# A change to a kernel

A Trainium2 kernel in raw Bass. Each change is traced through the code before it is run; then its result is given, and at the end why.

## The inputs

From the reference program:

~~~python
kernel_name = 'mk_conv_preact_d1_conv_nchw64_8447ec'
_drawn_inputs = setup_inputs
def setup_inputs(seed: int = 0):
    np.random.seed(seed)
    _w = jnp.asarray
    def _rec_inputs():
        import jax
        import jax.numpy as jnp
        _gk = jax.random.key(seed)
        x = -0.0009438 + 1 * jax.random.normal(jax.random.fold_in(_gk, 1), (2, 64, 96, 96), jnp.float32)
        return x
    x = _rec_inputs()
    def _L0_conv_setup():
        import jax, jax.numpy as jnp
        import numpy as np
        C = 64
        def conv1x1(x, w, b):
            return jnp.einsum('bchw,oc->bohw', x, w) + b[None, :, None, None]
        key = jax.random.key(seed)
        ks = jax.random.split(key, 7)
        B, H, W = (2, 96, 96)
        s = 1.0 / np.sqrt(C)
        return {'frame': jax.random.normal(ks[0], (B, C, H, W), dtype=jnp.float32), 'theta_w': jax.random.uniform(ks[1], (C, C), jnp.float32, -s, s), 'theta_b': jax.random.uniform(ks[2], (C,), jnp.float32, -s, s), 'phi_w': jax.random.uniform(ks[3], (C, C), jnp.float32, -s, s), 'phi_b': jax.random.uniform(ks[4], (C,), jnp.float32, -s, s), 'W_w': jax.random.uniform(ks[5], (C, C), jnp.float32, -s, s), 'W_b': jax.random.uniform(ks[6], (C,), jnp.float32, -s, s)}
    _L0_conv_all = _L0_conv_setup()
    _L0_conv_in = {k: v for k, v in _L0_conv_all.items() if k in ('theta_w', 'theta_b', 'phi_w', 'phi_b', 'W_w', 'W_b', )}
    del _L0_conv_all
    return {
        "x": x,
        "L0_conv_theta_w": _L0_conv_in["theta_w"],
        "L0_conv_theta_b": _L0_conv_in["theta_b"],
        "L0_conv_phi_w": _L0_conv_in["phi_w"],
        "L0_conv_phi_b": _L0_conv_in["phi_b"],
        "L0_conv_W_w": _L0_conv_in["W_w"],
        "L0_conv_W_b": _L0_conv_in["W_b"],
    }
def setup_inputs(seed=0):
    import zlib
    import numpy as np
    out = dict(_drawn_inputs(seed))
    spreads = {}
    factors = {}
    for name, (base, spread) in spreads.items():
        noise = np.random.default_rng([zlib.crc32(name.encode()), seed]).standard_normal(out[name].shape)
        drawn = base * np.exp(spread * noise) if base else spread * noise
        out[name] = jnp.asarray(drawn.astype(out[name].dtype))
    for name, factor in factors.items():
        out[name] = (out[name] * factor).astype(out[name].dtype)
    return out
~~~

## The kernel

This version passes the check below.

~~~python
from contextlib import ExitStack
import concourse.bass as bass
from concourse import mybir
F32 = mybir.dt.float32
I32 = mybir.dt.int32
ACT = mybir.ActivationFunctionType
ALU = mybir.AluOpType
AX = mybir.AxisListType
NORM_GROUPS = 32
NORM_EPS = 1e-5
P = 128
HALF = 512
CHUNK = 2 * HALF
G = 3
RING = 3
SLOTS = 12
LOAD = 3
LOW_LAG = 10
UP_LAG = LOW_LAG + 1
ADD_LAG = UP_LAG + 1
PREPARE = 5
RSQRT_GUESS = 0x5F3759DF
NEWTON_STEPS = 3
def attention_kernel(nc, x, wide_weights, narrow_weights, out):
    B, C, N = x.shape
    NCH = N // CHUNK
    UNITS = NCH * G
    GROUPS = N // (P * G)
    TG = B * GROUPS
    GM = G * P
    SWAP = GROUPS - 1
    LAST = TG * NCH - 1
    TAIL = TG * NCH - LOW_LAG
    assert C * 2 == P and N % CHUNK == 0 and N % GM == 0 and B == 2
    assert UNITS % RING == 0
    with ExitStack() as ctx:
        def sb(name, shape, dt=F32):
            return ctx.enter_context(nc.sbuf_tensor(name, shape, dt))
        def sem(name):
            return ctx.enter_context(nc.semaphore(name))
        probs = sb("probs", [P, SLOTS, G, CHUNK])
        g = sb("g", [P, NCH, HALF])
        acc = sb("acc", [P, NCH, HALF])
        v_scaled = sb("v_scaled", [P, 2, NCH, G, C])
        y = sb("y", [P, 2, G, P])
        v = sb("v", [P, 2, G, C])
        x_group = sb("x_group", [P, 2, GM])
        stage = sb("stage", [P, HALF])
        wide_sb = sb("wide_sb", [P, P + 1])
        norm_mean_sb, W_b = wide_sb[:, 0:P], wide_sb[:, P:P + 1]
        narrow_sb = v_scaled[0:C, 1, :, :, :].rearrange("p j b c -> p (j b c)")[:, 0:3 * P + C + 1]
        phi2_sb, theta2_sb, theta_b_wide = (narrow_sb[:, i * P:(i + 1) * P] for i in range(3))
        W_T_sb, phi_b = narrow_sb[:, 3 * P:3 * P + C], narrow_sb[:, 3 * P + C:3 * P + C + 1]
        made_weights = sb("made_weights", [P, 3 * C + 1])
        A_T, WX_T, v_bias = (made_weights[:, i * C:(i + 1) * C] for i in range(3))
        y_b = made_weights[:, 3 * C:3 * C + 1]
        neg_max = sb("neg_max", [P, 2, UNITS])
        chunk_sum = sb("chunk_sum", [P, 2, UNITS])
        neg_max_all = sb("neg_max_all", [P, G])
        max_diff = sb("max_diff", [P, UNITS])
        correction = sb("correction", [P, UNITS])
        corrected_sum = sb("corrected_sum", [P, UNITS])
        total = sb("total", [P, G])
        inv_total = sb("inv_total", [P, G])
        factor = sb("factor", [P, NCH, G])
        bn = sb("bn", [P, NCH, 6])
        half_stat = sb("half_stat", [P, B, 2])
        mean = sb("mean", [P, B])
        rstd = sb("rstd", [P, B])
        spread = sb("spread", [P, 1])
        second = sb("second", [P, B])
        variance = sb("variance", [P, 1])
        shifted = sb("shifted", [P, 1], I32)
        guess = sb("guess", [P, 1], I32)
        y0 = sb("y0", [P, 1])
        newton = sb("newton", [P, 1])
        root_step = sb("root_step", [P, 1])
        table_load = sb("table_load", [P, 1])
        ring = ctx.enter_context(nc.psum_tensor("ring", [P, RING, CHUNK], F32))
        zbank = ctx.enter_context(nc.psum_tensor("zbank", [P, 2, HALF], F32))
        weights_loaded = sem("weights_loaded")
        x0_loaded = [sem(f"x0_loaded{k}") for k in range(NCH // LOAD)]
        x_group_loaded = [sem(f"x_group_loaded{k}") for k in range(2)]
        stage_loaded = sem("stage_loaded")
        acc_loaded = [sem(f"acc_loaded{j}") for j in range(NCH)]
        out_stored = [sem(f"out_stored{j}") for j in range(NCH)]
        table_ready = sem("table_ready")
        weights_full = sem("weights_full")
        weights_made = sem("weights_made")
        bn_taken = sem("bn_taken")
        half_stat_made = sem("half_stat_made")
        second_made = sem("second_made")
        mean_full = sem("mean_full")
        mean_made = sem("mean_made")
        variance_full = sem("variance_full")
        variance_read = sem("variance_read")
        rstd_made = sem("rstd_made")
        stat_step = sem("stat_step")
        g0_ready = sem("g0_ready")
        g_ready = sem("g_ready")
        group0_ready = sem("group0_ready")
        group_ready = sem("group_ready")
        y_full = sem("y_full")
        v_full = sem("v_full")
        yv_read = sem("yv_read")
        scores_made = sem("scores_made")
        max_taken = sem("max_taken")
        probs_made = sem("probs_made")
        dve_step = sem("dve_step")
        diff_made = sem("diff_made")
        correction_made = sem("correction_made")
        factor_made = sem("factor_made")
        v_made = sem("v_made")
        z_done = sem("z_done")
        added = sem("added")
        x_halves = x.rearrange("b c (j h n) -> b h c j n", h=2, n=HALF)
        out_halves = out.rearrange("b c (j h n) -> b h c j n", h=2, n=HALF)
        V_PIECES = ((0, 1), (1, 3), (3, NCH))
        v_piece_at = {j0: i for i, (j0, _) in enumerate(V_PIECES)}
        LINKS = 4
        def place(c):
            return c // NCH, c % NCH
        def z_place(c):
            if c < TAIL:
                return zbank[:, c % 2, :]
            at = (c - TAIL) % (2 * RING)
            return ring[:, at // 2, at % 2 * HALF:(at % 2 + 1) * HALF]
        def turns(turn):
            for t in range(TG + 1):
                turn(t)
        block = ctx.enter_context(nc.Block())
        @block.sync
        def _(sp):
            for k in range(NCH // LOAD):
                js = slice(k * LOAD, (k + 1) * LOAD)
                sp.dma_start(acc[0:C, js, :], x_halves[0, 0, :, js, :]).then_inc(x0_loaded[k], 16)
            def load_group(batch, t, parity):
                m0 = (t - batch * GROUPS) * GM
                for h in range(2):
                    sp.dma_start(x_group[h * C:(h + 1) * C, parity, :],
                                 x[batch, :, bass.ds(m0, GM)]).then_inc(x_group_loaded[parity], 16)
            load_group(0, 0, 0)
            load_group(0, 1, 1)
            def load_stage(n):
                for h in range(2):
                    sp.dma_start(stage[h * C:(h + 1) * C, :], x_halves[1, h, :, n % NCH, :]
                                 ).then_inc(stage_loaded, 16)
            def store(c):
                group, j = place(c)
                sp.wait_ge(added, c + 1)
                for h in range(2):
                    sp.dma_start(out_halves[group // GROUPS, h, :, j, :],
                                 acc[h * C:(h + 1) * C, j, :]).then_inc(out_stored[j], 16)
            def reload(c):
                j = c % NCH
                sp.wait_ge(out_stored[j], 32)
                for h in range(2):
                    sp.dma_start(acc[h * C:(h + 1) * C, j, :], x_halves[1, h, :, j, :]).then_inc(acc_loaded[j], 16)
            def turn(t):
                if t + 2 < TG:
                    sp.wait_ge(v_full, t + 1)
                    sp.wait_ge(y_full, t + 1)
                    load_group((t + 2) // GROUPS, t + 2, t % 2)
                if t == SWAP - 1:
                    for n in range(NCH + 1):
                        if n:
                            sp.wait_ge(bn_taken, NCH + n)
                        load_stage(n)
                if t == SWAP:
                    for n in range(NCH + 1, 2 * NCH):
                        sp.wait_ge(g_ready, n - 1)
                        load_stage(n)
                for j in range(NCH):
                    if GROUPS <= t < GROUPS + 2:
                        c = NCH * t + j - ADD_LAG
                        if c // NCH == SWAP:
                            store(c)
                        if c >= 1 and (c - 1) // NCH == SWAP:
                            reload(c - 1)
            turns(turn)
            for c in range(LAST - NCH + 1, LAST + 1):
                store(c)
            for j in range(NCH):
                sp.wait_ge(out_stored[j], 32 * B)
        @block.tensor
        def _(pe):
            def scores(t, k):
                j, b = k // G, k % G
                if UNITS * t + k >= RING:
                    pe.wait_ge(probs_made, UNITS * t + k - RING + 1)
                if b == 0:
                    if t % GROUPS == 0:
                        if t == 0 and j == 0:
                            pe.wait_ge(g0_ready, 1)
                        else:
                            pe.wait_ge(g_ready, (NCH if t else 0) + j)
                    if t == 0 and j == 0:
                        pe.wait_ge(yv_read, 2)
                    if j == PREPARE + 1 and t < TG - 1:
                        pe.wait_ge(yv_read, 2 * t + 4)
                    if t == SWAP and j == 1:
                        pe.wait_ge(mean_made, 2)
                    if t == SWAP and j == 2:
                        pe.wait_ge(variance_read, 2)
                for r in range(2):
                    rows = slice(r * C, (r + 1) * C)
                    for half in range(2):
                        last = nc.tensor.matmul(
                            ring[half * C:(half + 1) * C, b, r * HALF:(r + 1) * HALF],
                            y[rows, t % 2, b, half * C:(half + 1) * C], g[rows, j, :], start=True, stop=True)
                last.then_inc(scores_made, 1)
            def second_product(row, c, b, first, final):
                group, j = place(c)
                rows = slice(row * C, (row + 1) * C)
                for h in range(2):
                    last = nc.tensor.matmul(
                        z_place(c)[h * C:(h + 1) * C, :], v_scaled[rows, group % 2, j, b, :],
                        probs[rows, c % SLOTS, b, h * HALF:(h + 1) * HALF], start=first, stop=final)
                return last
            def second_products(t, j, between):
                low, up = NCH * t + j - LOW_LAG, NCH * t + j - UP_LAG
                has_low, has_up = 0 <= low <= LAST, up >= 0
                if has_low:
                    group, at = place(low)
                    if at in v_piece_at:
                        pe.wait_ge(v_made, len(V_PIECES) * group + v_piece_at[at] + 1)
                    if low >= 2 and t < TG:
                        pe.wait_ge(added, low - 1)
                    if t == TG:
                        n = low - TAIL
                        if n < 2 * RING:
                            pe.wait_ge(probs_made, UNITS * TG - RING + n // 2 + 1)
                        else:
                            pe.wait_ge(added, low - 2 * RING + 1)
                for b in range(G):
                    if has_low:
                        last = second_product(0, low, b, b == 0, False)
                    if has_up:
                        if b == 0:
                            pe.wait_ge(z_done, NCH * t + j - LOW_LAG)
                        last = second_product(1, up, b, False, b == G - 1)
                    if b == 0:
                        between()
                last.then_inc(z_done, 1)
            def make_yv(t):
                parity = t % 2
                if t:
                    pe.wait_ge(group_ready, t)
                else:
                    pe.wait_ge(group0_ready, 1)
                lower, upper = x_group[0:C, parity, :], x_group[C:P, parity, :]
                for b in range(G):
                    for half in range(2):
                        m0 = b * P + half * C
                        last_v = nc.tensor.matmul(ring[half * C:(half + 1) * C, 0, b * C:(b + 1) * C],
                                                  lower[:, m0:m0 + C], WX_T[0:C, :], start=True, stop=True)
                        if b == 0:
                            last_y = nc.tensor.matmul(ring[half * C:(half + 1) * C, 0, HALF:HALF + GM],
                                                      A_T[C:P, :], upper, start=True, stop=True)
                last_y.then_inc(y_full, 1)
                last_v.then_inc(v_full, 1)
            def mean_over_group(stat, slot):
                return nc.tensor.matmul(ring[:, slot, 0:1], norm_mean_sb, stat, start=True, stop=True)
            pe.wait_ge(weights_loaded, 32)
            nc.tensor.matmul(ring[:, 0, 0:C], phi2_sb, theta2_sb[:, 0:C], start=True, stop=True)
            nc.tensor.matmul(ring[:, 0, C:2 * C], theta2_sb, W_T_sb, start=True, stop=True)
            nc.tensor.matmul(ring[:, 0, 2 * C:3 * C], theta_b_wide, W_T_sb, start=True, stop=True)
            nc.tensor.matmul(ring[:, 0, 3 * C:3 * C + 1], theta2_sb, phi_b, start=True, stop=True
                             ).then_inc(weights_full, 1)
            pe.wait_ge(half_stat_made, 1)
            mean_over_group(half_stat[:, 0, 0:1], 1).then_inc(mean_full, 1)
            pe.wait_ge(second_made, 1)
            mean_over_group(second[:, 0:1], 2).then_inc(variance_full, 1)
            pe.wait_ge(weights_made, 1)
            make_yv(0)
            def turn(t):
                for j in range(NCH):
                    if t < TG:
                        for k in range(G * j, G * j + G):
                            scores(t, k)
                    def between():
                        if j == PREPARE and t < TG - 1 or t == SWAP and j < 2:
                            pe.wait_ge(probs_made, UNITS * t + G * j + 1)
                        if j == PREPARE and t < TG - 1:
                            make_yv(t + 1)
                        if t == SWAP and j == 0:
                            pe.wait_ge(half_stat_made, 2)
                            mean_over_group(half_stat[:, 1, 0:1], 0).then_inc(mean_full, 1)
                        if t == SWAP and j == 1:
                            pe.wait_ge(second_made, 2)
                            mean_over_group(second[:, 1:2], 0).then_inc(variance_full, 1)
                    if NCH * t + j >= LOW_LAG:
                        second_products(t, j, between)
                    else:
                        between()
            turns(turn)
            for j in range(NCH, NCH + UP_LAG - NCH):
                second_products(TG, j, lambda: None)
        @block.scalar
        def _(act):
            for k in range(NCH // LOAD):
                js = slice(k * LOAD, (k + 1) * LOAD)
                act.dma_start(acc[C:P, js, :], x_halves[0, 1, :, js, :]).then_inc(x0_loaded[k], 16)
            act.wait_ge(table_ready, 1)
            nc.scalar.activation(table_load[:, :], table_load[:, :], ACT.Exp)
            def turn(t):
                if t == TG:
                    return
                for j in range(NCH):
                    if NCH * t + j >= SLOTS:
                        act.wait_ge(z_done, NCH * t + j - SLOTS + UP_LAG - LOW_LAG + 1)
                    for b in range(G):
                        k = G * j + b
                        act.wait_ge(max_taken, UNITS * t + k + 1)
                        nc.scalar.activation(probs[:, (NCH * t + j) % SLOTS, b, :], ring[:, b, :], ACT.Exp,
                                             bias=neg_max[:, t % 2, k:k + 1],
                                             accum_out=chunk_sum[:, t % 2, k:k + 1]).then_inc(probs_made, 1)
                act.wait_ge(diff_made, t + 1)
                nc.scalar.activation(correction[:, :], max_diff[:, :], ACT.Exp).then_inc(correction_made, 1)
            turns(turn)
        @block.vector
        def _(dve):
            stat_steps = [0]
            def stat_link(ins):
                stat_steps[0] += 1
                ins.then_inc(stat_step, 1)
                dve.wait_ge(stat_step, stat_steps[0])
            def aggregate(batch):
                dve.wait_ge(bn_taken, NCH * (batch + 1))
                nc.vector.bn_aggr(half_stat[:, batch, :], bn[:, :, :].rearrange("p j s -> p (j s)")
                                  ).then_inc(half_stat_made, 1)
            def second_moment(batch, slot):
                dve.wait_ge(mean_full, batch + 1)
                nc.vector.tensor_copy(mean[:, batch:batch + 1], ring[:, slot, 0:1]).then_inc(mean_made, 1)
                dve.wait_ge(mean_made, batch + 1)
                stat_link(nc.vector.tensor_tensor(spread[:, :], half_stat[:, batch, 0:1], mean[:, batch:batch + 1],
                                                  ALU.subtract))
                nc.vector.scalar_tensor_tensor(second[:, batch:batch + 1], spread[:, :], spread[:, :],
                                               half_stat[:, batch, 1:2], ALU.mult, ALU.add).then_inc(second_made, 1)
            def inverse_root(batch, slot):
                dve.wait_ge(variance_full, batch + 1)
                nc.vector.tensor_scalar(variance[:, :], ring[:, slot, 0:1], NORM_EPS, None,
                                        ALU.add).then_inc(variance_read, 1)
                dve.wait_ge(variance_read, batch + 1)
                stat_link(nc.vector.tensor_scalar(shifted[:, :], variance[:, :].bitcast(I32), 1, None,
                                                  ALU.logical_shift_right))
                stat_link(nc.vector.tensor_scalar(guess[:, :], shifted[:, :], -1.0, float(RSQRT_GUESS),
                                                  ALU.mult, ALU.add))
                root = guess[:, :].bitcast(F32)
                for s in range(NEWTON_STEPS):
                    stat_link(nc.vector.scalar_tensor_tensor(y0[:, :], root, variance[:, :], root, ALU.mult, ALU.mult))
                    stat_link(nc.vector.tensor_scalar(newton[:, :], y0[:, :], -0.5, 1.5, ALU.mult, ALU.add))
                    if s < NEWTON_STEPS - 1:
                        stat_link(nc.vector.tensor_tensor(root_step[:, :], root, newton[:, :], ALU.mult))
                        root = root_step[:, :]
                nc.vector.tensor_tensor(rstd[:, batch:batch + 1], root, newton[:, :], ALU.mult).then_inc(rstd_made, 1)
            def take_yv(t):
                parity = (t + 1) % 2
                dve.wait_ge(y_full, t + 2)
                nc.vector.tensor_scalar(y[:, parity, :, :].rearrange("p b m -> p (b m)"), ring[:, 0, HALF:HALF + GM],
                                        y_b, None, ALU.add).then_inc(yv_read, 1)
                dve.wait_ge(v_full, t + 2)
                if t > 0:
                    dve.wait_ge(v_made, len(V_PIECES) * t)
                nc.vector.tensor_tensor(v[:, parity, :, :], ring[:, 0, 0:G * C].rearrange("p (b c) -> p b c", b=G),
                                        v_bias.unsqueeze(1).to_broadcast([P, G, C]), ALU.add).then_inc(yv_read, 1)
            def add_z(t, j):
                c = NCH * t + j - ADD_LAG
                group, at = place(c)
                dve.wait_ge(z_done, NCH * t + j - ADD_LAG + 2)
                if group >= GROUPS:
                    dve.wait_ge(acc_loaded[at], 32)
                if group % GROUPS == SWAP:
                    ins = nc.vector.scalar_tensor_tensor(acc[:, at, :], z_place(c), W_b, acc[:, at, :],
                                                         ALU.add, ALU.add)
                else:
                    ins = nc.vector.tensor_tensor(acc[:, at, :], z_place(c), acc[:, at, :], ALU.add)
                ins.then_inc(added, 1)
            def take_max(t, k):
                dve.wait_ge(scores_made, UNITS * t + k + 1)
                nc.vector.tensor_reduce(neg_max[:, t % 2, k:k + 1], ring[:, k % RING, :],
                                        AX.X, ALU.max, negate=True).then_inc(max_taken, 1)
            def join_maxima(t):
                dve.wait_ge(max_taken, UNITS * t + UNITS)
                chunk_max = neg_max[:, t % 2, :].rearrange("p (j b) -> p j b", b=G)
                nc.vector.tensor_reduce(neg_max_all[:, :], chunk_max.rearrange("p j b -> p b j"), AX.X, ALU.min
                                        ).then_inc(dve_step, 1)
                dve.wait_ge(dve_step, LINKS * t + 1)
                nc.vector.tensor_tensor(max_diff[:, :].rearrange("p (j b) -> p j b", b=G),
                                        neg_max_all[:, :].unsqueeze(1).to_broadcast([P, NCH, G]),
                                        chunk_max, ALU.subtract).then_inc(diff_made, 1)
            def join_sums(t, parity):
                dve.wait_ge(correction_made, t + 1)
                dve.wait_ge(probs_made, UNITS * t + UNITS)
                nc.vector.tensor_tensor(corrected_sum[:, :], chunk_sum[:, parity, :], correction[:, :], ALU.mult
                                        ).then_inc(dve_step, 1)
                dve.wait_ge(dve_step, LINKS * t + 2)
                nc.vector.tensor_reduce(total[:, :], corrected_sum[:, :].rearrange("p (j b) -> p b j", b=G),
                                        AX.X, ALU.add).then_inc(dve_step, 1)
                dve.wait_ge(dve_step, LINKS * t + 3)
                nc.vector.reciprocal(inv_total[:, :], total[:, :]).then_inc(dve_step, 1)
                dve.wait_ge(dve_step, LINKS * t + 4)
                nc.vector.tensor_tensor(factor[:, :, :], correction[:, :].rearrange("p (j b) -> p j b", b=G),
                                        inv_total[:, :].unsqueeze(1).to_broadcast([P, NCH, G]),
                                        ALU.mult).then_inc(factor_made, 1)
            def normalise(dst, src, batch):
                return nc.vector.tensor_scalar(dst, src, mean[:, batch:batch + 1], rstd[:, batch:batch + 1],
                                               ALU.subtract, ALU.mult)
            nc.vector.memset(table_load[:, :], 0.0).then_inc(table_ready, 1)
            for k in range(NCH // LOAD):
                if k == NCH // LOAD - 1:
                    dve.wait_ge(weights_full, 1)
                    nc.vector.tensor_copy(made_weights[:, :], ring[:, 0, 0:3 * C + 1]).then_inc(weights_made, 1)
                dve.wait_ge(x0_loaded[k], 32)
                for j in range(k * LOAD, (k + 1) * LOAD):
                    nc.vector.bn_stats(bn[:, j, :], acc[:, j, :]).then_inc(bn_taken, 1)
            aggregate(0)
            second_moment(0, 1)
            inverse_root(0, 2)
            dve.wait_ge(rstd_made, 1)
            dve.wait_ge(x_group_loaded[0], 32)
            normalise(x_group[:, 0, :], x_group[:, 0, :], 0).then_inc(group0_ready, 1)
            normalise(g[:, 0, :], acc[:, 0, :], 0).then_inc(g0_ready, 1)
            take_yv(-1)
            def turn(t):
                for j in range(NCH):
                    if NCH * t + j >= ADD_LAG:
                        add_z(t, j)
                    if t == TG:
                        if j == 0:
                            join_sums(TG - 1, (TG - 1) % 2)
                        continue
                    for k in range(G * j, G * j + G):
                        take_max(t, k)
                        if k == 0 and t:
                            join_sums(t - 1, (t - 1) % 2)
                    if j == NCH - 1:
                        join_maxima(t)
                    if j == PREPARE and t < TG - 1:
                        take_yv(t)
                    if t == SWAP - 1:
                        dve.wait_ge(stage_loaded, 32 * (j + 1))
                        nc.vector.bn_stats(bn[:, j, :], stage[:, :]).then_inc(bn_taken, 1)
                        if j == NCH - 1:
                            aggregate(1)
                    if t == SWAP and j == 0:
                        second_moment(1, 0)
                    if t == SWAP and j == 1:
                        inverse_root(1, 0)
            turns(turn)
            for j in range(NCH, NCH + ADD_LAG - NCH):
                add_z(TG, j)
        @block.gpsimd
        def _(pool):
            for dst, src in ((narrow_sb, narrow_weights), (wide_sb, wide_weights)):
                pool.dma_start(dst[:, :], src).then_inc(weights_loaded, 16)
            def normalise(dst, src, batch):
                return nc.gpsimd.tensor_scalar(dst, src, mean[:, batch:batch + 1], rstd[:, batch:batch + 1],
                                               ALU.subtract, ALU.mult)
            def normalise_group(t):
                parity = (t + 1) % 2
                pool.wait_ge(rstd_made, (t + 1) // GROUPS + 1)
                pool.wait_ge(x_group_loaded[parity], 32 * ((t + 1) // 2 + 1))
                group = x_group[:, parity, :]
                normalise(group, group, (t + 1) // GROUPS).then_inc(group_ready, 1)
            pool.wait_ge(rstd_made, 1)
            for j in range(1, NCH):
                normalise(g[:, j, :], acc[:, j, :], 0).then_inc(g_ready, 1)
            def turn(t):
                if t:
                    parity = (t - 1) % 2
                    pool.wait_ge(factor_made, t)
                    if t >= 2:
                        pool.wait_ge(z_done, NCH * t - 2 * NCH + 1)
                    for j0, j1 in V_PIECES:
                        nc.gpsimd.tensor_tensor(
                            v_scaled[:, parity, j0:j1, :, :],
                            v[:, parity, :, :].unsqueeze(1).to_broadcast([P, j1 - j0, G, C]),
                            factor[:, j0:j1, :].unsqueeze(3).to_broadcast([P, j1 - j0, G, C]),
                            ALU.mult).then_inc(v_made, 1)
                if t < TG - 1:
                    normalise_group(t)
                if t == SWAP:
                    for j in range(NCH):
                        n = NCH + j
                        pool.wait_ge(stage_loaded, 32 * (n + 1))
                        pool.wait_ge(scores_made, UNITS * SWAP + G * j + G)
                        normalise(g[:, j, :], stage[:, :], 1).then_inc(g_ready, 1)
            turns(turn)
def kernel(x, L0_conv_theta_w, L0_conv_theta_b, L0_conv_phi_w, L0_conv_phi_b, L0_conv_W_w, L0_conv_W_b):
    import numpy as np
    import concourse.bacc as bacc
    from concourse.bass_utils import run_bass_kernel_spmd as run
    x = np.asarray(x)
    B, C, H, W = x.shape
    channel = np.arange(2 * C) % C
    per_group = C // NORM_GROUPS
    same = channel[:, None] // per_group == channel[None, :] // per_group
    theta, phi, W_out, theta_b, phi_b, W_b = (np.asarray(a) for a in (
        L0_conv_theta_w, L0_conv_phi_w, L0_conv_W_w, L0_conv_theta_b, L0_conv_phi_b, L0_conv_W_b))
    norm_mean = np.where(same, np.float32(1 / (2 * per_group)), np.float32(0))
    arrays = {
        "x": np.ascontiguousarray(x.reshape(B, C, H * W)),
        "wide_weights": np.concatenate([norm_mean, np.tile(W_b, 2)[:, None]], axis=1),
        "narrow_weights": np.concatenate([np.tile(phi, (1, 2)), np.tile(theta, (1, 2)),
                                          np.tile(theta_b[:, None], (1, 2 * C)), W_out.T, phi_b[:, None]], axis=1),
    }
    nc = bacc.Bacc("TRN2", target_bir_lowering=False, num_devices=1)
    args = [nc.dram_tensor(name, a.shape, mybir.dt.from_np(a.dtype), kind="ExternalInput").ap()
            for name, a in arrays.items()]
    out = nc.dram_tensor("out", (B, C, H * W), F32, kind="ExternalOutput").ap()
    attention_kernel(nc, *args, out)
    result = run(nc, [arrays], core_ids=[0])
    return result.results[0]["out"].reshape(B, C, H, W)
~~~

## The check

Each version is built for the chip and then run in the instruction-level simulator with its race detector on. The run must end, and the outputs must be finite and agree with the reference within bounds. A version can fail by a data race, a semaphore race, a deadlock, NaN or inf, wrong values, a read of memory that it has not written, or a refusal by the build. The simulator fills memory that was never written with NaN and refuses most reads of bytes that still belong to an earlier tile.

## Change 1, to the kernel above

~~~diff
--- before.py
+++ after.py
@@ -17,6 +17,7 @@
 LOAD = 3
 LOW_LAG = 10
 UP_LAG = LOW_LAG + 1
+V_AT, V_STEP, Y_AT = 192, 192, 256
 ADD_LAG = UP_LAG + 1
 PREPARE = 5
 RSQRT_GUESS = 0x5F3759DF
@@ -28,6 +29,7 @@
     GROUPS = N // (P * G)
     TG = B * GROUPS
     GM = G * P
+    OWN = GM // 2
     SWAP = GROUPS - 1
     LAST = TG * NCH - 1
     TAIL = TG * NCH - LOW_LAG
@@ -42,7 +44,7 @@
         g = sb("g", [P, NCH, HALF])
         acc = sb("acc", [P, NCH, HALF])
         v_scaled = sb("v_scaled", [P, 2, NCH, G, C])
-        y = sb("y", [P, 2, G, P])
+        y = sb("y", [P, 2, GM])
         v = sb("v", [P, 2, G, C])
         x_group = sb("x_group", [P, 2, GM])
         stage = sb("stage", [P, HALF])
@@ -100,9 +102,10 @@
         g_ready = sem("g_ready")
         group0_ready = sem("group0_ready")
         group_ready = sem("group_ready")
-        y_full = sem("y_full")
-        v_full = sem("v_full")
+        row0_full = sem("row0_full")
+        row1_full = sem("row1_full")
         yv_read = sem("yv_read")
+        y_copied = [sem(f"y_copied{k}") for k in range(2)]
         scores_made = sem("scores_made")
         max_taken = sem("max_taken")
         probs_made = sem("probs_made")
@@ -141,6 +144,12 @@
                                  x[batch, :, bass.ds(m0, GM)]).then_inc(x_group_loaded[parity], 16)
             load_group(0, 0, 0)
             load_group(0, 1, 1)
+            def copy_y(t):
+                parity = t % 2
+                sp.wait_ge(yv_read, 2 * t + 1)
+                for h in range(2):
+                    own, other = slice(h * C, (h + 1) * C), slice((1 - h) * C, (2 - h) * C)
+                    sp.dma_start(y[other, parity, OWN:GM], y[own, parity, 0:OWN]).then_inc(y_copied[parity], 16)
             def load_stage(n):
                 for h in range(2):
                     sp.dma_start(stage[h * C:(h + 1) * C, :], x_halves[1, h, :, n % NCH, :]
@@ -157,9 +166,11 @@
                 for h in range(2):
                     sp.dma_start(acc[h * C:(h + 1) * C, j, :], x_halves[1, h, :, j, :]).then_inc(acc_loaded[j], 16)
             def turn(t):
+                if t < TG - 1:
+                    copy_y(t + 1)
                 if t + 2 < TG:
-                    sp.wait_ge(v_full, t + 1)
-                    sp.wait_ge(y_full, t + 1)
+                    sp.wait_ge(row0_full, t + 1)
+                    sp.wait_ge(row1_full, t + 1)
                     load_group((t + 2) // GROUPS, t + 2, t % 2)
                 if t == SWAP - 1:
                     for n in range(NCH + 1):
@@ -196,6 +207,8 @@
                             pe.wait_ge(g_ready, (NCH if t else 0) + j)
                     if t == 0 and j == 0:
                         pe.wait_ge(yv_read, 2)
+                    if t and j == 0:
+                        pe.wait_ge(y_copied[t % 2], 32 * ((t + 1) // 2))
                     if j == PREPARE + 1 and t < TG - 1:
                         pe.wait_ge(yv_read, 2 * t + 4)
                     if t == SWAP and j == 1:
@@ -205,9 +218,10 @@
                 for r in range(2):
                     rows = slice(r * C, (r + 1) * C)
                     for half in range(2):
+                        m0 = (b * P + half * C + r * OWN) % GM
                         last = nc.tensor.matmul(
                             ring[half * C:(half + 1) * C, b, r * HALF:(r + 1) * HALF],
-                            y[rows, t % 2, b, half * C:(half + 1) * C], g[rows, j, :], start=True, stop=True)
+                            y[rows, t % 2, m0:m0 + C], g[rows, j, :], start=True, stop=True)
                 last.then_inc(scores_made, 1)
             def second_product(row, c, b, first, final):
                 group, j = place(c)
@@ -242,23 +256,44 @@
                     if b == 0:
                         between()
                 last.then_inc(z_done, 1)
-            def make_yv(t):
-                parity = t % 2
-                if t:
-                    pe.wait_ge(group_ready, t)
-                else:
-                    pe.wait_ge(group0_ready, 1)
-                lower, upper = x_group[0:C, parity, :], x_group[C:P, parity, :]
+            def make_first_yv():
+                pe.wait_ge(group0_ready, 1)
+                lower, upper = x_group[0:C, 0, :], x_group[C:P, 0, :]
                 for b in range(G):
                     for half in range(2):
                         m0 = b * P + half * C
                         last_v = nc.tensor.matmul(ring[half * C:(half + 1) * C, 0, b * C:(b + 1) * C],
                                                   lower[:, m0:m0 + C], WX_T[0:C, :], start=True, stop=True)
-                        if b == 0:
-                            last_y = nc.tensor.matmul(ring[half * C:(half + 1) * C, 0, HALF:HALF + GM],
-                                                      A_T[C:P, :], upper, start=True, stop=True)
-                last_y.then_inc(y_full, 1)
-                last_v.then_inc(v_full, 1)
+                for half in range(2):
+                    for part in range(2):
+                        m0 = (half + part) % 2 * OWN
+                        at = HALF + part * OWN
+                        last_y = nc.tensor.matmul(ring[half * C:(half + 1) * C, 0, at:at + OWN],
+                                                  A_T[C:P, :], upper[:, m0:m0 + OWN], start=True, stop=True)
+                last_v.then_inc(row0_full, 1)
+                last_y.then_inc(row1_full, 1)
+            def make_yv(t):
+                parity = t % 2
+                pe.wait_ge(group_ready, t)
+                for b in (0, 2, 1):
+                    r = b // 2
+                    rows = slice(r * C, (r + 1) * C)
+                    for half in range(2):
+                        m0 = b * P + half * C
+                        last = nc.tensor.matmul(
+                            ring[half * C:(half + 1) * C, 0, V_AT + b * V_STEP:V_AT + b * V_STEP + C],
+                            x_group[rows, parity, m0:m0 + C], WX_T[rows, :], start=True, stop=True)
+                last_of_row = [None, None]
+                for half in range(2):
+                    for r in range(2):
+                        rows = slice(r * C, (r + 1) * C)
+                        m0 = half * OWN + r * OWN // 2
+                        at = r * HALF + Y_AT
+                        last_of_row[r] = nc.tensor.matmul(
+                            ring[half * C:(half + 1) * C, 0, at:at + OWN // 2],
+                            A_T[rows, :], x_group[rows, parity, m0:m0 + OWN // 2], start=True, stop=True)
+                last_of_row[0].then_inc(row0_full, 1)
+                last_of_row[1].then_inc(row1_full, 1)
             def mean_over_group(stat, slot):
                 return nc.tensor.matmul(ring[:, slot, 0:1], norm_mean_sb, stat, start=True, stop=True)
             pe.wait_ge(weights_loaded, 32)
@@ -272,7 +307,7 @@
             pe.wait_ge(second_made, 1)
             mean_over_group(second[:, 0:1], 2).then_inc(variance_full, 1)
             pe.wait_ge(weights_made, 1)
-            make_yv(0)
+            make_first_yv()
             def turn(t):
                 for j in range(NCH):
                     if t < TG:
@@ -356,13 +391,20 @@
                 nc.vector.tensor_tensor(rstd[:, batch:batch + 1], root, newton[:, :], ALU.mult).then_inc(rstd_made, 1)
             def take_yv(t):
                 parity = (t + 1) % 2
-                dve.wait_ge(y_full, t + 2)
-                nc.vector.tensor_scalar(y[:, parity, :, :].rearrange("p b m -> p (b m)"), ring[:, 0, HALF:HALF + GM],
-                                        y_b, None, ALU.add).then_inc(yv_read, 1)
-                dve.wait_ge(v_full, t + 2)
+                dve.wait_ge(row0_full, t + 2)
+                dve.wait_ge(row1_full, t + 2)
+                if t < 0:
+                    y_made = ring[:, 0, HALF:HALF + GM]
+                    v_parts = ring[:, 0, 0:G * C].rearrange("p (b c) -> p b c", b=G)
+                    nc.vector.tensor_scalar(y[:, 0, :], y_made, y_b, None, ALU.add).then_inc(yv_read, 1)
+                else:
+                    y_made = ring[:, 0, :].rearrange("p (r n) -> p r n", r=2)[:, :, Y_AT:Y_AT + OWN // 2]
+                    v_parts = ring[:, 0, V_AT:V_AT + G * V_STEP].rearrange("p (b c) -> p b c", b=G)[:, :, 0:C]
+                    nc.vector.tensor_scalar(y[:, parity, 0:OWN].rearrange("p (r n) -> p r n", r=2), y_made,
+                                            y_b, None, ALU.add).then_inc(yv_read, 1)
                 if t > 0:
                     dve.wait_ge(v_made, len(V_PIECES) * t)
-                nc.vector.tensor_tensor(v[:, parity, :, :], ring[:, 0, 0:G * C].rearrange("p (b c) -> p b c", b=G),
+                nc.vector.tensor_tensor(v[:, parity, :, :], v_parts,
                                         v_bias.unsqueeze(1).to_broadcast([P, G, C]), ALU.add).then_inc(yv_read, 1)
             def add_z(t, j):
                 c = NCH * t + j - ADD_LAG
~~~

### Trace

1. The diff in order.
- Constants: `V_AT, V_STEP, Y_AT = 192, 192, 256` are column offsets in `ring` slot 0. `OWN = GM // 2` is 192.
- `y` becomes `[P, 2, GM]`, the same bytes as before.
- Semaphores `y_full`/`v_full` become `row0_full`/`row1_full`; `y_copied[2]` is new.
- Sync: `copy_y` copies half of `y` across partition halves. It is called first in each `turn`, and `load_group` now waits on the row semaphores.
- PE `scores`: adds a wait on `y_copied` and rotates the column offset for row 1.
- PE: `make_first_yv` serves group 0; a new `make_yv` is split over both row tiles.
- DVE `take_yv`: waits on both rows and has two read layouts.

2. Sizes. N = 9216, NCH = 9, UNITS = 27, GROUPS = 24, TG = 48, GM = 384, SWAP = 23. One `ring` slot is 1024 fp32, which is two PSUM banks of 512.

3. Does the rotated layout of `y` agree with `scores`? For r=0 the offset is b*128 + half*64. For r=1 it is that plus 192 modulo 384, for example b=1, half=1: (192+192)%384 = 0. All offsets are multiples of 64, so no slice wraps past 384. Row 1 must therefore hold m 192..383 at positions 0..191 and m 0..191 at 192..383. In `make_first_yv`, half 1 uses m0 = 192 for part 0 and 0 for part 1, which is that layout. In `make_yv`, half 1 writes m 192..287 (r=0) and 288..383 (r=1), packed by `take_yv` into positions 0..191. `copy_y` with h=0 puts rows 0..63, m 0..191 into rows 64..127 at 192..383, and h=1 does the converse. The values agree.

4. PSUM columns in the new `make_yv`. The v pieces sit at 192..255, 384..447 (both r=0, bank 0) and 576..639 (b=2, r=1, bank 1). The y pieces sit at 256..351 (bank 0) and 768..863 (bank 1). There is no overlap. The Trainium skill's PSUM page warns that different row tiles may not write one bank together; here row tile 0 stays in bank 0 and row tile 1 in bank 1. Every matmul is a single closed group, so clearing written bits harms nothing. The DVE views read 192+192b with 64 columns, and r*512+256 with 96 columns, which match.

5. Are the operands of row 1 present? `WX_T` and `A_T` come from products with the doubled `theta2_sb` and `phi2_sb` over 128 output partitions, so both halves hold the same rows. `x_group` is loaded into both halves by `load_group`. Closed.

6. Signals for the rows. `last_of_row[0]` is the half=1, r=0 matmul, issued after both r=0 v products; `last_of_row[1]` is the corresponding r=1 one. The skill's TensorE page states that matmuls start and complete in program order, so each increment covers its row. `take_yv(t)` waits for t+2 on both, and make call number t+2 is `make_yv(t+1)`. The counts match.

7. Count of `y_copied`. Parity 1 gets copies for t=1,3,...,47, and the PE waits 32*((t+1)//2): 32 at t=1, 64 at t=3, 768 at t=47, which is 24 copies of 32. Parity 0 has its first copy at t=2, with a wait of 32*1. Can a later copy fill an earlier wait? The copy for t+2 needs `make_yv(t+2)`, issued in PE turn t+1, after the PE passed its wait for t. It cannot.

8. Reuse of `y`. The copy for t+1 writes positions last read by the scores of t-1. It follows a DVE `yv_read` that followed `make_yv(t+1)`, which the PE issues after those scores. The next DVE write to that parity follows scores that waited on the copy. Ordered both ways.

9. What does the new wait do to the sync queue? The queue executes its waits in order. `turn(t)` now starts with `copy_y(t + 1)`, whose line `sp.wait_ge(yv_read, 2 * t + 1)` has t replaced by t+1, so it needs 2t+3. `take_yv(-1)` gives 1 and 2; `take_yv(t)` gives 2t+3 and 2t+4. That call sits in DVE turn t at `j == PREPARE`, which is j=5.
 - t=0: sync waits for 3, DVE reaches j=5 and gives it, and `load_group(2, ...)` then goes out. It is needed only by `normalise_group(1)` in Pool turn 1. Fine.
 - t=10: the wait is for 23, supplied at j=5 of turn 10; the load serves `normalise_group(11)`. Fine.

10. Does anything in sync turn t have to happen before DVE turn t, j=5? Turn t=22 is SWAP-1, where sync issues `load_stage(0)` only after `copy_y(23)`, that is, after `yv_read` reaches 2*23+1 = 47. Before DVE turn 22, j=5, the calls `take_yv(-1)` to `take_yv(21)` are 23 calls and give 46. In the same DVE turn, at j=0, `if t == SWAP - 1: dve.wait_ge(stage_loaded, 32 * (j + 1))` needs 32.

11. Can another source raise `stage_loaded` by then? Only `load_stage` increments it, and its callers are the blocks `t == SWAP - 1` and `t == SWAP` of the sync turn. None runs before sync turn 22, so the count is 0. DVE stops at turn 22, j=0 with `yv_read` at 46. Sync stops at the head of turn 22 wanting 47. Increment 47 is DVE's own, five trips later on a queue that is halted, and no other engine raises `yv_read`. The cycle is closed on every schedule. In the old code the same turn waited only for `v_full` and `y_full` at 23 before its first staging load, both raised by `make_yv(22)` in PE turn 21, so the staging load went out early.

12. The rest, briefly. `load_group` coming later in each turn still precedes its consumer in the next one. The shapes in `take_yv` are 2 by 96 on both sides and 3 by 64 on both sides. The DMA copies touch disjoint columns (0..191 read, 192..383 written).

13. Weighing: values, banks, copy counts and buffer reuse close. The one fault is the mutual wait between sync (`yv_read` 47) and DVE (`stage_loaded` 32) in turn 22, certain and independent of timing. The forecast is a hang before any output of batch 1.

Verdict before the run: it deadlocks (chance of passing: 3 in 100).

### Result

The version deadlocked.

~~~text
DeadlockException: Deadlock detected!
simulate(): machine quiescent with 58 timeline(s) still parked — deadlock:
  core 0 I-15336: parked on SemWait { wait: SyncWait { sync_type: semaphore, id: 147, ant_name: Some("max_taken"), wait_mode: sem_ge_imm, wait_value: Some(598), wait_reg: None }, receive_overhead_ns: 8 }
  core 0 I-19038: parked on SemWait { wait: SyncWait { sync_type: semaphore, id: 106, ant_name: Some("stage_loaded"), wait_mode: sem_ge_imm, wait_value: Some(32), wait_reg: None }, receive_overhead_ns: 7 }
[cut]
~~~

## Trying a fix

Steps 9 to 11 found this. `stage_loaded` 32 is the vector wait in turn 22, j=0; `max_taken` 598 = 27*22+3+1 is the scalar engine's wait for k=3. The staging loads for j=0 to j=4 need to precede `copy_y(23)` on the sync queue; later copies may keep that place.

~~~diff
--- before.py
+++ after.py
@@ -167,6 +167,4 @@
                     sp.dma_start(acc[h * C:(h + 1) * C, j, :], x_halves[1, h, :, j, :]).then_inc(acc_loaded[j], 16)
             def turn(t):
-                if t < TG - 1:
-                    copy_y(t + 1)
                 if t + 2 < TG:
                     sp.wait_ge(row0_full, t + 1)
@@ -178,4 +176,6 @@
                             sp.wait_ge(bn_taken, NCH + n)
                         load_stage(n)
+                if t < TG - 1:
+                    copy_y(t + 1)
                 if t == SWAP:
                     for n in range(NCH + 1, 2 * NCH):
~~~

In turn 22 the loads now wait only for `bn_taken`, up to 18, which the vector engine reaches without the copy. `copy_y(23)` follows and is first needed by the scores of turn 23. In turn 23 the copy still precedes staging, but those tiles are first needed through `g_ready` in turn 24. Store and reload keep their order. The risk is a race on `y` or the split PSUM reads that the hang hid; the recount finds none. Chance of passing: 88 in 100.

The patched version passed the check.

The pass bears out that issuing the staging loads before `copy_y(23)` breaks the cycle; it was not run on a chip. The patch cures the fault but orders more than needed: that copy now follows `bn_taken` 18, although its data is ready at j=5. In turn `SWAP`, `copy_y(24)` still holds back `load_stage(10)`, an extra order without a cycle. "wait only for `bn_taken`" is false: `row0_full` and `row1_full` 23 come first.

## Why change 1 failed

The rule that decides the case comes from the code: one queue's waits run in order, so a wait at the head of a turn holds back everything issued later in it, whether or not that work depends on it. Before the change, the waits ahead of the first staging load in that turn were for Tensor work of the turn before, so that load did not need Vector's current turn. A chip would hang too, since the waits cannot be met (not run).

The trace in hindsight. Steps 10 and 11 decided it, and the message confirms both the staging wait and a stop in trip j=0 of turn 22. Sync's wait for `yv_read` 47 is not among the printed lines; it follows from the code. The hang shows turns 0 to 21 running through, so step 9's sample turns hold up to there. It does not test the values or later `y_copied` waits; the patched version's pass settles those for the simulator, with the same layout and the same `copy_y` body.

To carry over. When a wait is added to an in-order queue, list what that queue issues after it, in the same turn and in later ones, and check, special turns such as `SWAP - 1` included, whether the engine that must satisfy the wait needs any of it first, directly or through another engine.
